# A change to a kernel

A Trainium2 kernel in raw Bass. Each change is traced through the code before it is run; then its result is given, and at the end why.

## The inputs

From the reference program:

~~~python
kernel_name = 'mk_hybrid_d1_jaxref_r8_423da1'
~~~

The reference program's inputs, by name, type and shape:

~~~text
L0_attn_a_x: float32 [8, 512, 128]
L0_attn_a_WQ: float32 [16, 8, 128]
L0_attn_a_WK: float32 [16, 8, 128]
L0_attn_a_WV: float32 [16, 8, 128]
L0_attn_a_WO: float32 [16, 128, 8]
L0_attn_b_W_q: float32 [128, 128]
L0_attn_b_W_k: float32 [128, 128]
L0_attn_b_W_v: float32 [128, 128]
L0_attn_b_W_o: float32 [128, 128]
L0_ffn_W_r: float32 [128, 128]
L0_ffn_W_k: float32 [128, 128]
L0_ffn_W_v: float32 [128, 128]
L0_ffn_mu_r: float32 [128]
L0_ffn_mu_k: float32 [128]
~~~

## The kernel

This version passes the check below.

~~~python
from contextlib import ExitStack
import concourse.bass as bass
from concourse import mybir
F32 = mybir.dt.float32
BF16 = mybir.dt.bfloat16
ALU = mybir.AluOpType
ACT = mybir.ActivationFunctionType
AX = mybir.AxisListType
P = 128
BATCH, SEQ, DM = 8, 512, 128
HEADS, DH = 16, 8
LAYERS = 2
UNITS = LAYERS * BATCH
TILES = SEQ // P
GROUPS, GH = 4, 4
SLOTS = GROUPS
PARTS = 3
Q_TERMS = [0, 0, 0, 1, 1, 2]
K_TERMS = [0, 1, 2, 0, 1, 0]
TERM_RUNS = [(0, 0, 3, 0, 0), (0, 3, 2, 1, 0), (0, 5, 1, 2, 0), (1, 0, 3, 0, 1), (1, 3, 2, 0, 1), (1, 5, 1, 0, 0)]
TERM_ROWS = DH * len(Q_TERMS)
AUG_ROWS = TERM_ROWS + PARTS
HALF = 64
OW = 32
EPS = 1e-5
MASKED = -3.0e38
TWO_ONES = 1.0 + 0x3F80 / 2.0 ** 23
P1_UNITS = 12
P2_UNITS = 12
RING = 3
P1_LIST = [(0, [0, 2]), (0, [1, 3]), (1, [0, 2]), (1, [1, 3])] + [(2, [j]) for j in range(4)] + [(3, [j]) for j in range(4)]
P2_LIST = [(0, [j]) for j in (1, 0, 3, 2)] + [(1, [j]) for j in (1, 0, 3, 2)] + [(2, [1, 3]), (2, [0, 2]), (3, [1, 3]), (3, [0, 2])]
P2_UP_TO = [4, 8, 10, 12]
P_OFF = [0, 512, 896, 1152]
P_LEN = 1280
STEPS = P1_UNITS
PV_AT = {2: 0, 5: 1, 8: 2, 10: 3}
MASK_AT = {3: 0, 7: 1, 9: 2, 11: 3}
ROUNDS = [
    [(1, "xn_t", 1, 0), (2, "attn_t", -2, 0), (4, "max_t", -1, 3), (5, "oproj", -2, 0), (8, "qproj", 1, 0),
     (10, "kproj", 1, 0)],
    [(3, "fx_t", -2, 0), (5, "max_t", 0, 0), (8, "fk", -2, 0), (10, "fr", -2, 0)],
    [(4, "max_t", 0, 1), (7, "fv", -2, 0)],
    [(1, "onat", -1, 0), (3, "max_t", 0, 2), (5, "onat", -1, 1), (7, "onat", -1, 2), (9, "onat", -1, 3),
     (11, "vproj", 1, 0)],
]
PER_UNIT = {"attn_t": 1, "max_t": 4, "oproj": 1, "xn_t": 1, "qproj": 1, "kproj": 1, "fx_t": 1, "fk": 1,
            "fr": 1, "onat": 4, "fv": 1, "vproj": 1}
FIRST_BODY, LOOP_FROM, LOOP_TO, LAST_BODY = -2, 3, UNITS - 2, UNITS + 1
def active(v):
    return not isinstance(v, int) or 0 <= v < UNITS
def turned(v):
    return not isinstance(v, int) or v > 0
def layer_of(v):
    return v // BATCH if isinstance(v, int) else (v >> 3).with_bounds(min_val=0, max_val=LAYERS - 1)
def max_group(u, s):
    return (u, s - 1) if s >= 1 else (u - 1, 3)
def pass2_group(u, s):
    return (u, s - 2) if s >= 2 else (u - 1, s + 2)
def pv_group(u, s):
    return (u, 0) if s == 3 else (u - 1, s + 1)
def build(nc, x_d, w_d, wf_d, mu_d, rope_d, out_d):
    with ExitStack() as ctx:
        def sb(name, shape, dt=F32):
            return ctx.enter_context(nc.sbuf_tensor(name, shape, dt))
        def ps(name, shape):
            return ctx.enter_context(nc.psum_tensor(name, shape, F32))
        def sem(name):
            return ctx.enter_context(nc.semaphore(name))
        x_sb = sb("x_sb", [P, UNITS * SEQ])
        w_all = sb("w_all", [P, LAYERS * 4 * DM])
        w_qkv = sb("w_qkv", [P, 3 * DM])
        w_o = sb("w_o", [P, DM])
        w_ffn = sb("w_ffn", [P, 3 * DM])
        mu = sb("mu", [P, 2])
        rope = sb("rope", [P, LAYERS * 2 * 2 * SEQ])
        ident = sb("ident", [P, P])
        ident_b = sb("ident_b", [P, P], BF16)
        causal = sb("causal", [P, GH * P], BF16)
        eps_t = sb("eps_t", [P, TILES])
        mhalf = sb("mhalf", [P, TILES])
        zero_t = sb("zero_t", [P, TILES])
        bn = [sb(f"bn{i}", [P, TILES, 6]) for i in range(2)]
        mv = [sb(f"mv{i}", [P, TILES, 2]) for i in range(2)]
        ve = [sb(f"ve{i}", [P, TILES]) for i in range(2)]
        rstd = [sb(f"rstd{i}", [P, TILES]) for i in range(2)]
        nmean = [sb(f"nmean{i}", [P, TILES]) for i in range(2)]
        nbias = [sb(f"nbias{i}", [P, TILES]) for i in range(2)]
        xn = [sb(f"xn{i}", [P, SEQ]) for i in range(2)]
        xn_t = sb("xn_t", [P, SEQ])
        qk = sb("qk", [P, 2 * SEQ])
        qk_sw = sb("qk_sw", [P, 2 * SEQ])
        qk_rot = sb("qk_rot", [P, 2 * SEQ])
        qk_rest = sb("qk_rest", [P, 2 * SEQ])
        parts = sb("parts", [P, PARTS, 2, SEQ], BF16)
        aug = sb("aug", [P, 2, HEADS // 2, SEQ], BF16)
        v_nat = sb("v_nat", [P, TILES, HEADS, DH])
        v_aug = sb("v_aug", [P, TILES, HEADS, OW])
        nmax = [sb(f"nmax{i}", [P, TILES, 2, 2]) for i in range(2)]
        nmax_r = sb("nmax_r", [P, TILES, 2, 2])
        nmax_p = sb("nmax_p", [P, TILES, 2, 2, PARTS], BF16)
        nmax_t = sb("nmax_t", [2 * PARTS * 2, SEQ], BF16)
        probs = [sb(f"probs{i}", [P, GH, P_LEN]) for i in range(2)]
        o_t = sb("o_t", [P, GROUPS, SEQ])
        rsum = sb("rsum", [P, TILES, HEADS])
        attn = sb("attn", [P, TILES, HEADS, DH])
        attn_t = sb("attn_t", [P, SEQ])
        x_mid = sb("x_mid", [P, SEQ])
        fx = sb("fx", [P, 1 + SEQ])
        fd = sb("fd", [P, SEQ])
        f_xk = sb("f_xk", [P, SEQ])
        f_xr = sb("f_xr", [P, SEQ])
        k_relu = sb("k_relu", [P, SEQ])
        k_sq = sb("k_sq", [P, SEQ])
        gate = sb("gate", [P, SEQ])
        gate1 = sb("gate1", [P, SEQ])
        gated = sb("gated", [P, SEQ])
        terms_d = nc.dram_tensor("terms", (2, len(Q_TERMS), P, SEQ), BF16).ap()
        p1 = ps("p1", [P, RING, 512])
        p2 = ps("p2", [P, RING, 512])
        pv = ps("pv", [P, 512])
        shared = ps("shared", [P, 512])
        shared_b = shared[:, :].bitcast(BF16)
        x_in = [sem(f"x_in{i}") for i in range(3)]
        w_all_in, const_in, rope_in = sem("w_all_in"), sem("const_in"), sem("rope_in")
        setup = sem("setup")
        zeroed = sem("zeroed")
        x_ready = sem("x_ready")
        w_in, wo_in, swap_in = sem("w_in"), sem("wo_in"), sem("swap_in")
        aug_in = [sem(f"aug_in{g}") for g in range(GROUPS)]
        terms_out = sem("terms_out")
        max_in = [sem(f"max_in{g}") for g in range(GROUPS)]
        made = {n: sem(f"made_{n}") for n in PER_UNIT}
        taken = {n: sem(f"taken_{n}") for n in PER_UNIT}
        ln_stat = [sem(f"ln_stat{i}") for i in range(2)]
        ln_mv = [sem(f"ln_mv{i}") for i in range(2)]
        ln_ve = [sem(f"ln_ve{i}") for i in range(2)]
        ln_rstd = [sem(f"ln_rstd{i}") for i in range(2)]
        ln_nmean = [sem(f"ln_nmean{i}") for i in range(2)]
        ln_bias = [sem(f"ln_bias{i}") for i in range(2)]
        ln_done = [sem(f"ln_done{i}") for i in range(2)]
        rope_c, rope_s, rope_done = sem("rope_c"), sem("rope_s"), sem("rope_done")
        part0, rest0, part1, part2 = sem("part0"), sem("rest0"), sem("part1"), sem("part2")
        v_copied = sem("v_copied")
        p1_full, p1_max = sem("p1_full"), sem("p1_max")
        max_p = sem("max_p")
        p2_full, exp_done, mask_done = sem("p2_full"), sem("exp_done"), sem("mask_done")
        pv_full, o_out = sem("pv_full"), sem("o_out")
        rsum_done = sem("rsum_done")
        f_diff, f_xk_done, f_xr_done, sq_done = sem("f_diff"), sem("f_xk_done"), sem("f_xr_done"), sem("sq_done")
        gate_done, gated_done = sem("gate_done"), sem("gated_done")
        out_done = sem("out_done")
        SETUP = 13
        block = ctx.enter_context(nc.Block())
        def due(eng, count):
            if isinstance(count, int):
                return max(count, 0)
            value = eng.to_reg(count)
            eng.wait_ge(setup, SETUP)
            return value
        def x_at(v):
            if isinstance(v, int):
                return x_sb[:, (v % UNITS) * SEQ:(v % UNITS + 1) * SEQ]
            return x_sb[:, bass.ds((v % UNITS) * SEQ, SEQ)]
        def rope_table(v, k, side=None):
            first, n = (0, 2 * SEQ) if side is None else (side * SEQ, SEQ)
            return rope[:, bass.ds(layer_of(v) * (4 * SEQ) + (k * 2 * SEQ + first), n)]
        def bank_before(u, s, step):
            order = [(ss, st, n, du, k) for ss in range(SLOTS) for st, n, du, k in ROUNDS[ss]]
            at = [(ss, st) for ss, st, *_ in order].index((s, step))
            for back in range(1, 3 * len(order)):
                i = at - back
                body = i // len(order)
                _, _, n, du, k = order[i % len(order)]
                v = u + (body + du)
                if isinstance(v, int) and v < 0 and u + body < FIRST_BODY:
                    return None
                if active(v):
                    return taken[n], v * PER_UNIT[n] + (k + 1)
            return None
        def run(eng, body):
            for u in range(FIRST_BODY, LOOP_FROM):
                body(u)
            with eng.Fori(LOOP_FROM, LOOP_TO) as u:
                body(u)
            for u in range(LOOP_TO, LAST_BODY + 1):
                body(u)
        @block.sync
        def _(sp):
            xr = x_d.rearrange("b (t p) d -> b p t d", p=P)
            def load_x(b, s):
                sp.dma_start(x_sb[:, b * SEQ:(b + 1) * SEQ].rearrange("p (t d) -> p t d", d=DM), xr[b]).then_inc(s, 16)
            load_x(0, x_in[0])
            sp.dma_start(w_all[:, :], w_d).then_inc(w_all_in, 16)
            sp.dma_start(w_ffn[:, :], wf_d).then_inc(const_in, 16)
            sp.dma_start(mu[:, :], mu_d).then_inc(const_in, 16)
            load_x(1, x_in[1])
            sp.wait_ge(w_all_in, 16)
            sp.wait_ge(setup, SETUP)
            def load_w(v):
                if not active(v):
                    return
                sp.wait_ge(made["vproj"], due(sp, v))
                layer = layer_of(v)
                sp.dma_start(w_qkv[:, :], w_all[:, bass.ds(layer * (4 * DM), 3 * DM)]).then_inc(w_in, 16)
            def load_wo(v):
                if not active(v):
                    return
                sp.wait_ge(made["oproj"], due(sp, v))
                layer = layer_of(v)
                sp.dma_start(w_o[:, :], w_all[:, bass.ds(layer * (4 * DM) + 3 * DM, DM)]).then_inc(wo_in, 16)
            def swap(v):
                if not active(v) or not turned(v):
                    return
                sp.wait_ge(taken["qproj"], due(sp, v + 1))
                sp.wait_ge(taken["kproj"], due(sp, v + 1))
                sp.wait_ge(rope_s, due(sp, v - 1))
                for k in range(2):
                    a, b = slice(k * HALF, (k + 1) * HALF), slice((1 - k) * HALF, (2 - k) * HALF)
                    sp.dma_start(qk_sw[a, :], qk[b, :]).then_inc(swap_in, 16)
            def send_terms(v):
                if not active(v):
                    return
                sp.wait_ge(part0, due(sp, (v + 1) * 2))
                sp.wait_ge(part1, due(sp, (v + 1) * 2))
                sp.wait_ge(part2, due(sp, (v + 1) * 2))
                for g in range(GROUPS):
                    sp.wait_ge(aug_in[g], due(sp, v * 32))
                for side, t0, n, part, step in TERM_RUNS:
                    src = parts[:, part, side, :].unsqueeze(1).broadcast_to([P, n, SEQ]) if step == 0 \
                        else parts[:, part:part + n, side, :]
                    sp.dma_start(terms_d[side, t0:t0 + n].rearrange("t p n -> p t n"), src).then_inc(terms_out, 16)
            def fetch_terms(v, g):
                if not active(v):
                    return
                sp.wait_ge(terms_out, due(sp, (v + 1) * (16 * len(TERM_RUNS))))
                sp.wait_ge(p2_full, due(sp, (v - 1) * (P2_UNITS * GROUPS) + P2_UNITS * (g + 1)))
                src = terms_d.rearrange("s t (d par pair) n -> par (t d) s pair n", par=2, d=DH)
                for par in range(2):
                    sp.dma_start(aug[HALF * par:HALF * par + TERM_ROWS, :, 2 * g:2 * g + 2, :],
                                 src[par][:, :, 2 * g:2 * g + 2, :]).then_inc(aug_in[g], 16)
            def put_max(v, g):
                if not active(v):
                    return
                sp.wait_ge(taken["max_t"], due(sp, v * 4 + (g + 1)))
                for par in range(2):
                    row = HALF * par + TERM_ROWS
                    for jj in range(2):
                        src = nmax_t[6 * par + 3 * jj:6 * par + 3 * jj + PARTS, :]
                        sp.dma_start(aug[row:row + PARTS, 0, 2 * g + jj, :], src).then_inc(max_in[g], 16)
            def body(u):
                if isinstance(u, int) and u == -1:
                    sp.dma_start(rope[:, 4 * SEQ:8 * SEQ], rope_d).then_inc(rope_in, 16)
                    for b in range(2, BATCH):
                        load_x(b, x_in[2])
                fetch_terms(u, 1)
                put_max(u - 1, 3)
                swap(u + 1)
                fetch_terms(u, 2)
                put_max(u, 0)
                load_wo(u - 1)
                fetch_terms(u, 3)
                put_max(u, 1)
                send_terms(u + 1)
                put_max(u, 2)
                fetch_terms(u + 1, 0)
                load_w(u + 2)
            run(sp, body)
            orr = out_d.rearrange("b (t p) d -> b p t d", p=P)
            for b in range(BATCH):
                sp.wait_ge(x_ready, 2 * BATCH + b + 1)
                sp.dma_start(orr[b], x_sb[:, b * SEQ:(b + 1) * SEQ].rearrange("p (t d) -> p t d", d=DM)).then_inc(out_done, 16)
            sp.wait_ge(out_done, 16 * BATCH)
        @block.tensor
        def _(pe):
            pe.wait_ge(setup, SETUP)
            pe.wait_ge(const_in, 32)
            def pass1(u, g, i):
                if not active(u):
                    return
                if i == 0:
                    pe.wait_ge(aug_in[g], due(pe, (u + 1) * 32))
                n = GROUPS * P1_UNITS
                pe.wait_ge(p1_max, due(pe, u * n + (P1_UNITS * g + i - RING + 1)))
                bank = i % RING
                qt, heads = P1_LIST[i]
                length = (qt + 1) * P
                out = p1[:, bank, 0:len(heads) * length].rearrange("p (h k) -> p h k", h=len(heads))
                pe.matmul(out[:, :, qt * P:length], ident_b[:, :],
                          causal[:, 0:len(heads) * P].rearrange("p (h k) -> p h k", h=len(heads)),
                          start=True, stop=False, skip_group_check=True)
                for n_, j in enumerate(heads):
                    row, pair = HALF * (j % 2), 2 * g + j // 2
                    last = pe.matmul(out[:, n_, :], aug[row:row + TERM_ROWS, 0, pair, qt * P:(qt + 1) * P],
                                     aug[row:row + TERM_ROWS, 1, pair, 0:length],
                                     start=False, stop=True, skip_group_check=True)
                last.then_inc(p1_full, 1)
            def pass2(v, g, i):
                if not active(v):
                    return
                if i == 0:
                    pe.wait_ge(max_in[g], due(pe, (v + 1) * (16 * 4)))
                n = GROUPS * P2_UNITS
                pe.wait_ge(exp_done, due(pe, v * n + (P2_UNITS * g + i - RING + 1)))
                kt, heads = P2_LIST[i]
                width = SEQ - kt * P
                for m, j in enumerate(heads):
                    row, pair = HALF * (j % 2), 2 * g + j // 2
                    last = pe.matmul(p2[:, i % RING, m * width:(m + 1) * width],
                                     aug[row:row + AUG_ROWS, 1, pair, kt * P:(kt + 1) * P],
                                     aug[row:row + AUG_ROWS, 0, pair, kt * P:SEQ], start=True, stop=True)
                last.then_inc(p2_full, 1)
            def times_v(v, g, kt):
                if not active(v):
                    return
                if kt == 0:
                    if isinstance(v, int):
                        pe.wait_ge(o_out, due(pe, v * 4 + g))
                pe.wait_ge(mask_done, due(pe, v * 16 + (4 * g + kt + 1)))
                for j in range(GH):
                    last = pe.matmul(pv[OW * j:OW * (j + 1), kt * P:SEQ], v_aug[:, kt, GH * g + j, :],
                                     probs[g % 2][:, j, P_OFF[kt]:P_OFF[kt] + SEQ - kt * P],
                                     start=(kt == 0), stop=(kt == TILES - 1), tile_position=(0, OW * j))
                if kt == TILES - 1:
                    last.then_inc(pv_full, 1)
            def tile_t(i):
                return slice(i * P, (i + 1) * P)
            def shared_round(u, s, step, name, dv, k):
                v = u + dv
                if not active(v):
                    return
                before = bank_before(u, s, step)
                if name == "xn_t":
                    pe.wait_ge(ln_done[0], due(pe, (v + 1) * TILES))
                    if before:
                        pe.wait_ge(before[0], due(pe, before[1]))
                    for t in range(TILES):
                        last = pe.transpose(shared[:, tile_t(t)], xn[0][:, tile_t(t)], ident[:, :])
                elif name in ("qproj", "kproj"):
                    if name == "qproj":
                        pe.wait_ge(taken["xn_t"], due(pe, v + 1))
                        pe.wait_ge(w_in, due(pe, (v + 1) * 16))
                    w = 0 if name == "qproj" else 1
                    if before:
                        pe.wait_ge(before[0], due(pe, before[1]))
                    last = pe.matmul(shared[:, :], w_qkv[:, tile_t(w)], xn_t[:, :], start=True, stop=True)
                elif name == "vproj":
                    if before:
                        pe.wait_ge(before[0], due(pe, before[1]))
                    for t in range(TILES):
                        last = pe.matmul(shared[:, tile_t(t)], xn_t[:, tile_t(t)], w_qkv[:, tile_t(2)], start=True, stop=True)
                elif name == "max_t":
                    pe.wait_ge(max_p, due(pe, v * 16 + (4 * k + 4)))
                    if before:
                        pe.wait_ge(before[0], due(pe, before[1]))
                    for t in range(TILES):
                        last = pe.transpose(shared_b[0:4 * PARTS, tile_t(t)],
                                            nmax_p[:, t, :, :, :].rearrange("p a b k -> p (a b k)"), ident_b[:, :])
                elif name == "onat":
                    if k == 0:
                        pe.wait_ge(o_out, due(pe, v * 4 + 4))
                    if before:
                        pe.wait_ge(before[0], due(pe, before[1]))
                    for g in range(GROUPS):
                        last = pe.transpose(shared[:, tile_t(g)], o_t[:, g, tile_t(k)], ident[:, :])
                elif name == "attn_t":
                    if before:
                        pe.wait_ge(before[0], due(pe, before[1]))
                    for t in range(TILES):
                        last = pe.transpose(shared[:, tile_t(t)], attn[:, t, :, :].rearrange("p h d -> p (h d)"), ident[:, :])
                elif name == "oproj":
                    pe.wait_ge(taken["attn_t"], due(pe, v + 1))
                    pe.wait_ge(wo_in, due(pe, (v + 1) * 16))
                    if before:
                        pe.wait_ge(before[0], due(pe, before[1]))
                    for t in range(TILES):
                        last = pe.matmul(shared[:, tile_t(t)], attn_t[:, tile_t(t)], w_o[:, :], start=True, stop=True)
                elif name == "fx_t":
                    pe.wait_ge(ln_done[1], due(pe, (v + 1) * TILES))
                    if before:
                        pe.wait_ge(before[0], due(pe, before[1]))
                    for t in range(TILES):
                        last = pe.transpose(shared[:, tile_t(t)], xn[1][:, tile_t(t)], ident[:, :])
                elif name == "fk":
                    pe.wait_ge(f_xk_done, due(pe, v + 1))
                    if before:
                        pe.wait_ge(before[0], due(pe, before[1]))
                    last = pe.matmul(shared[:, :], w_ffn[:, tile_t(1)], f_xk[:, :], start=True, stop=True)
                elif name == "fr":
                    pe.wait_ge(f_xr_done, due(pe, v + 1))
                    if before:
                        pe.wait_ge(before[0], due(pe, before[1]))
                    for t in range(TILES):
                        last = pe.matmul(shared[:, tile_t(t)], f_xr[:, tile_t(t)], w_ffn[:, tile_t(0)], start=True, stop=True)
                elif name == "fv":
                    pe.wait_ge(sq_done, due(pe, v + 1))
                    if before:
                        pe.wait_ge(before[0], due(pe, before[1]))
                    for t in range(TILES):
                        last = pe.matmul(shared[:, tile_t(t)], k_sq[:, tile_t(t)], w_ffn[:, tile_t(2)], start=True, stop=True)
                last.then_inc(made[name], 1)
            def body(u):
                for s in range(SLOTS):
                    for i in range(STEPS):
                        pass1(u, s, i)
                        pass2(*pass2_group(u, s), i)
                        if i in PV_AT:
                            times_v(*pv_group(u, s), PV_AT[i])
                        for step, name, dv, k in ROUNDS[s]:
                            if step == i:
                                shared_round(u, s, step, name, dv, k)
            run(pe, body)
        @block.scalar
        def _(act):
            act.wait_ge(setup, SETUP)
            def exps(v, g, i):
                if not active(v):
                    return
                if i == 0:
                    act.wait_ge(pv_full, due(act, v * 4 + (g - 1)))
                act.wait_ge(p2_full, due(act, v * (GROUPS * P2_UNITS) + (P2_UNITS * g + i + 1)))
                kt, heads = P2_LIST[i]
                width = SEQ - kt * P
                src = p2[:, i % RING, 0:len(heads) * width].rearrange("p (h q) -> p h q", h=len(heads))
                dst = probs[g % 2][:, heads[0]:heads[-1] + 1:2, P_OFF[kt]:P_OFF[kt] + width]
                act.activation(dst, src, ACT.Exp).then_inc(exp_done, 1)
            def out_copy(v, g):
                if not active(v):
                    return
                act.wait_ge(made["onat"], due(act, v * 4))
                act.wait_ge(pv_full, due(act, v * 4 + (g + 1)))
                act.copy(o_t[:, g, :], pv[:, :]).then_inc(o_out, 1)
            def take(v, name, k):
                if not active(v) or name in ("onat", "oproj", "fv"):
                    return
                if name == "xn_t":
                    act.wait_ge(made["vproj"], due(act, v))
                    act.wait_ge(made["xn_t"], due(act, v + 1))
                    act.copy(xn_t[:, :], shared[:, :]).then_inc(taken[name], 1)
                elif name in ("qproj", "kproj"):
                    side = 0 if name == "qproj" else 1
                    act.wait_ge(swap_in, due(act, (v - 1) * 32))
                    act.wait_ge(rope_c, due(act, v * 2))
                    act.wait_ge(made[name], due(act, v + 1))
                    act.copy(qk[:, side * SEQ:(side + 1) * SEQ], shared[:, :]).then_inc(taken[name], 1)
                elif name == "vproj":
                    act.wait_ge(v_copied, due(act, v * 4))
                    act.wait_ge(made[name], due(act, v + 1))
                    act.copy(v_nat[:, :, :, :].rearrange("p t h d -> p (t h d)"), shared[:, :]).then_inc(taken[name], 1)
                elif name == "max_t":
                    w, k0 = (v, k - 1) if k else (v - 1, 3)
                    if active(w):
                        act.wait_ge(max_in[k0], due(act, (w + 1) * (16 * 4)))
                    act.wait_ge(made[name], due(act, v * 4 + (k + 1)))
                    act.copy(nmax_t[:, :], shared_b[0:4 * PARTS, 0:SEQ]).then_inc(taken[name], 1)
                elif name == "attn_t":
                    act.wait_ge(made["oproj"], due(act, v))
                    act.wait_ge(made[name], due(act, v + 1))
                    act.copy(attn_t[:, :], shared[:, :]).then_inc(taken[name], 1)
                elif name == "fx_t":
                    act.wait_ge(f_xk_done, due(act, v))
                    act.wait_ge(f_xr_done, due(act, v))
                    act.wait_ge(made[name], due(act, v + 1))
                    act.copy(fx[:, 1:1 + SEQ], shared[:, :]).then_inc(taken[name], 1)
                elif name == "fk":
                    act.wait_ge(sq_done, due(act, v))
                    act.wait_ge(made[name], due(act, v + 1))
                    act.activation(k_relu[:, :], shared[:, :], ACT.Relu).then_inc(taken[name], 1)
                elif name == "fr":
                    act.wait_ge(gate_done, due(act, v))
                    act.wait_ge(made[name], due(act, v + 1))
                    act.activation(gate[:, :], shared[:, :], ACT.Tanh, scale=0.5).then_inc(taken[name], 1)
            def normalise(v, which, x, t):
                if not active(v):
                    return
                if t == 0:
                    act.wait_ge(ln_rstd[which], due(act, v + 1))
                    act.wait_ge(ln_bias[which], due(act, v + 1))
                    act.wait_ge(made["xn_t" if which == 0 else "fx_t"], due(act, v))
                act.activation(xn[which][:, t * P:(t + 1) * P], x[:, t * P:(t + 1) * P], ACT.Identity,
                               scale=rstd[which][:, t:t + 1], bias=nbias[which][:, t:t + 1]).then_inc(ln_done[which], 1)
            def cast_part(v, k, side):
                if not active(v):
                    return
                half = slice(side * SEQ, (side + 1) * SEQ)
                if k == 0:
                    act.wait_ge(terms_out, due(act, v * (16 * len(TERM_RUNS))))
                    if turned(v):
                        act.wait_ge(rope_done, due(act, v))
                    else:
                        act.wait_ge(rope_c, 2)
                    act.copy(parts[:, 0, side, :], qk_rot[:, half]).then_inc(part0, 1)
                else:
                    act.wait_ge(rest0, due(act, v * 2 + (side + 1)))
                    act.copy(parts[:, 1, side, :], qk_rest[:, half]).then_inc(part1, 1)
            def body(u):
                for s in range(SLOTS):
                    for i in range(STEPS):
                        if i == 11:
                            out_copy(*pv_group(u, s))
                        exps(*pass2_group(u, s), i)
                        for step, name, dv, k in ROUNDS[s]:
                            if step == i:
                                take(u + dv, name, k)
                        if (s, i) in ((0, 10), (0, 11), (1, 0), (1, 1)):
                            normalise(u - 2, 1, x_mid, (i + 2) % STEPS)
                        if (s, i) in ((1, 11), (2, 1)):
                            cast_part(u + 1, 0, s - 1)
                        if s == 2 and i in (5, 7):
                            cast_part(u + 1, 1, i // 2 - 2)
                        if s == 3 and 4 <= i < 4 + TILES and active(u + 2):
                            normalise(u + 2, 0, x_at(u + 2), i - 4)
            run(act, body)
        @block.vector
        def _(dve):
            dve.memset(fx[:, 0:1], 0.0).then_inc(setup, 1)
            dve.memset(eps_t[:, :], EPS).then_inc(setup, 1)
            dve.memset(mhalf[:, :], -0.5).then_inc(setup, 1)
            dve.memset(zero_t[:, :], 0.0).then_inc(setup, 1)
            dve.memset(rope[:, 0:SEQ], DH ** -0.5).then_inc(setup, 1)
            dve.memset(rope[:, SEQ:2 * SEQ], 1.0).then_inc(setup, 1)
            for par in range(2):
                ones = slice(HALF * par + HALF // 2, HALF * (par + 1))
                dve.memset(aug[ones, 1, :, :].rearrange("p a n -> p (a n)").bitcast(F32), TWO_ONES).then_inc(setup, 1)
            dve.wait_ge(x_in[0], 16)
            dve.sem_inc(x_ready, BATCH)
            dve.wait_ge(setup, SETUP)
            def row_max(u, g, i):
                if not active(u):
                    return
                if i == 0:
                    w, g0 = (u, g - 2) if g >= 2 else (u - 1, g + 2)
                    if active(w):
                        dve.wait_ge(max_p, due(dve, w * 16 + (4 * g0 + 3)))
                dve.wait_ge(p1_full, due(dve, u * (GROUPS * P1_UNITS) + (P1_UNITS * g + i + 1)))
                qt, heads = P1_LIST[i]
                length = (qt + 1) * P
                src = p1[:, i % RING, 0:len(heads) * length].rearrange("p (h k) -> p h k", h=len(heads))
                jj, par = heads[0] // 2, heads[0] % 2
                if len(heads) == 2:
                    dst = nmax[g % 2][:, qt, par, :]
                else:
                    dst = nmax[g % 2][:, qt, par, jj:jj + 1]
                dve.tensor_reduce(dst, src, AX.X, ALU.max, negate=True).then_inc(p1_max, 1)
            def stats(v, which, x, t):
                if not active(v):
                    return
                if t == 0:
                    dve.wait_ge(ln_bias[which], due(dve, v))
                dve.bn_stats(bn[which][:, t, :], x[:, t * P:(t + 1) * P]).then_inc(ln_stat[which], 1)
            def mean_var(v, which):
                if not active(v):
                    return
                dve.wait_ge(ln_stat[which], due(dve, (v + 1) * TILES))
                for t in range(TILES):
                    last = dve.bn_aggr(mv[which][:, t, :], bn[which][:, t, :])
                last.then_inc(ln_mv[which], 1)
            def first_stats(v, t):
                if not active(v):
                    return
                if t == 0:
                    if isinstance(v, int) and v < 3:
                        dve.wait_ge(x_in[v], 16 if v < 2 else 16 * (BATCH - 2))
                    dve.wait_ge(x_ready, due(dve, v + 1))
                stats(v, 0, x_at(v), t)
            def divide(v, k):
                if not active(v):
                    return
                if k == 0:
                    dve.wait_ge(made["attn_t"], due(dve, v))
                dve.wait_ge(made["onat"], due(dve, v * 4 + (k + 1)))
                o = shared[:, :].rearrange("p (h c) -> p h c", c=OW)
                dve.reciprocal(rsum[:, k, :], o[:, :, DH]).then_inc(rsum_done, 1)
                dve.wait_ge(rsum_done, due(dve, v * 4 + (k + 1)))
                dve.tensor_tensor(attn[:, k, :, :], o[:, :, 0:DH],
                                  rsum[:, k, :].unsqueeze(2).broadcast_to([P, HEADS, DH]), ALU.mult)\
                    .then_inc(taken["onat"], 1)
            def add_attn(v):
                if not active(v):
                    return
                dve.wait_ge(made["oproj"], due(dve, v + 1))
                dve.wait_ge(x_ready, due(dve, v + BATCH))
                dve.tensor_tensor(x_mid[:, :], shared[:, :], x_at(v), ALU.add).then_inc(taken["oproj"], 1)
            def rotate_cos(v, side):
                if not active(v):
                    return
                if isinstance(v, int) and v == 2:
                    dve.wait_ge(rope_in, 16)
                half = slice(side * SEQ, (side + 1) * SEQ)
                dve.wait_ge(part0, due(dve, v * 2))
                dve.wait_ge(rest0, due(dve, v * 2))
                dve.wait_ge(taken["kproj" if side else "qproj"], due(dve, v + 1))
                dve.tensor_tensor(qk_rot[:, half], qk[:, half], rope_table(v, 0, side), ALU.mult).then_inc(rope_c, 1)
            def shift_diff(v):
                if not active(v):
                    return
                dve.wait_ge(f_xk_done, due(dve, v))
                dve.wait_ge(f_xr_done, due(dve, v))
                dve.wait_ge(taken["fx_t"], due(dve, v + 1))
                dve.tensor_tensor(fd[:, :], fx[:, 1:1 + SEQ], fx[:, 0:SEQ], ALU.subtract).then_inc(f_diff, 1)
            def mix(v, k):
                if not active(v):
                    return
                dst, done, reader = ((f_xr, f_xr_done, "fr"), (f_xk, f_xk_done, "fk"))[k]
                dve.wait_ge(made[reader], due(dve, v))
                dve.wait_ge(f_diff, due(dve, v + 1))
                dve.scalar_tensor_tensor(out=dst[:, :], in0=fd[:, :], scalar=mu[:, k:k + 1], in1=fx[:, 0:SEQ],
                                         op0=ALU.mult, op1=ALU.add).then_inc(done, 1)
            def open_gate(v):
                if not active(v):
                    return
                dve.wait_ge(taken["fr"], due(dve, v + 1))
                dve.tensor_scalar(gate1[:, :], gate[:, :], 0.5, 0.5, ALU.mult, ALU.add).then_inc(gate_done, 1)
            def use_gate(v):
                if not active(v):
                    return
                dve.wait_ge(x_ready, due(dve, BATCH + v))
                dve.wait_ge(gate_done, due(dve, v + 1))
                dve.wait_ge(made["fv"], due(dve, v + 1))
                dve.tensor_tensor(gated[:, :], shared[:, :], gate1[:, :], ALU.mult).then_inc(taken["fv"], 1)
            def body(u):
                for s in range(SLOTS):
                    for i in range(STEPS):
                        row_max(u, s, i)
                        for step, name, dv, k in ROUNDS[s]:
                            if step == i and name == "onat":
                                divide(u + dv, k)
                        if s == 1 and i in (0, 1):
                            rotate_cos(u + 1, i)
                        if s == 0 and i == 5:
                            add_attn(u - 2)
                        if s == 0 and i in (6, 7) and active(u - 2):
                            if i == 6:
                                dve.wait_ge(taken["oproj"], due(dve, (u - 2) + 1))
                            stats(u - 2, 1, x_mid, 2 * i - 12)
                            stats(u - 2, 1, x_mid, 2 * i - 11)
                        if s == 0 and i == 7:
                            mean_var(u - 2, 1)
                        if s == 1 and i == 4:
                            shift_diff(u - 2)
                        if s == 1 and i == 5:
                            mix(u - 2, 1)
                        if s == 1 and i == 7:
                            mix(u - 2, 0)
                        if s == 1 and i == 11:
                            open_gate(u - 2)
                        if s == 2 and i == 8:
                            use_gate(u - 2)
                        if s == 2 and 2 <= i < 2 + TILES:
                            first_stats(u + 2, i - 2)
                        if s == 2 and i == 6:
                            mean_var(u + 2, 0)
            run(dve, body)
        @block.gpsimd
        def _(pool):
            pool.memset(ident[:, :], 0.0).then_inc(zeroed, 1)
            pool.memset(ident_b[:, :], 0.0).then_inc(zeroed, 1)
            pool.memset(causal[:, :], 0.0).then_inc(zeroed, 1)
            pool.memset(v_aug[:, :, :, :], 1.0).then_inc(setup, 1)
            pool.memset(rope[:, 2 * SEQ:4 * SEQ], 0.0).then_inc(setup, 1)
            pool.wait_ge(zeroed, 3)
            pool.affine_select(out=ident[:, :], in_=ident[:, :], compare_op=ALU.not_equal, fill=1.0, base=0,
                               pattern=[[-1, P]], channel_multiplier=1).then_inc(setup, 1)
            pool.affine_select(out=ident_b[:, :], in_=ident_b[:, :], compare_op=ALU.not_equal, fill=1.0, base=0,
                               pattern=[[-1, P]], channel_multiplier=1).then_inc(setup, 1)
            pool.affine_select(out=causal[:, :].rearrange("p (h k) -> p h k", h=GH),
                               in_=causal[:, :].rearrange("p (h k) -> p h k", h=GH), compare_op=ALU.is_ge,
                               fill=MASKED, base=0, pattern=[[0, GH], [-1, P]], channel_multiplier=1)\
                .then_inc(setup, 1)
            pool.wait_ge(setup, SETUP)
            def copy(out, in_):
                return pool.tensor_copy(out, in_)
            def split_max(v, g):
                if not active(v):
                    return
                src, at = nmax[g % 2], v * 16 + 4 * g
                w, g0 = (v, g - 1) if g else (v - 1, 3)
                if active(w):
                    pool.wait_ge(made["max_t"], due(pool, w * 4 + (g0 + 1)))
                pool.wait_ge(p1_max, due(pool, v * (GROUPS * P1_UNITS) + P1_UNITS * (g + 1)))
                copy(nmax_p[:, :, :, :, 0], src[:, :, :, :]).then_inc(max_p, 1)
                pool.wait_ge(max_p, due(pool, at + 1))
                pool.tensor_tensor(nmax_r[:, :, :, :], src[:, :, :, :], nmax_p[:, :, :, :, 0], ALU.subtract).then_inc(max_p, 1)
                pool.wait_ge(max_p, due(pool, at + 2))
                copy(nmax_p[:, :, :, :, 1], nmax_r[:, :, :, :]).then_inc(max_p, 1)
                pool.wait_ge(max_p, due(pool, at + 3))
                pool.tensor_tensor(nmax_p[:, :, :, :, 2], nmax_r[:, :, :, :], nmax_p[:, :, :, :, 1], ALU.subtract)\
                    .then_inc(max_p, 1)
            def mask(v, g, kt):
                if not active(v):
                    return
                pool.wait_ge(exp_done, due(pool, v * (GROUPS * P2_UNITS) + (P2_UNITS * g + P2_UP_TO[kt])))
                blk = probs[g % 2][:, :, P_OFF[kt]:P_OFF[kt] + P]
                pool.affine_select(out=blk, in_=blk, compare_op=ALU.is_ge, fill=0.0, base=0,
                                   pattern=[[0, GH], [1, P]], channel_multiplier=-1).then_inc(mask_done, 1)
            def place_v(v, g):
                if not active(v):
                    return
                pool.wait_ge(taken["vproj"], due(pool, v + 1))
                pool.wait_ge(pv_full, due(pool, (v - 1) * 4 + (g + 1)))
                copy(v_aug[:, :, GH * g:GH * (g + 1), 0:DH], v_nat[:, :, GH * g:GH * (g + 1), :]).then_inc(v_copied, 1)
            def inv_std(v, which):
                if not active(v):
                    return
                pool.wait_ge(ln_done[which], due(pool, v * TILES))
                pool.wait_ge(ln_mv[which], due(pool, v + 1))
                pool.tensor_tensor(ve[which][:, :], mv[which][:, :, 1], eps_t[:, :], ALU.add).then_inc(ln_ve[which], 1)
                pool.wait_ge(ln_ve[which], due(pool, v + 1))
                pool.tensor_tensor(rstd[which][:, :], ve[which][:, :], mhalf[:, :], ALU.pow).then_inc(ln_rstd[which], 1)
                pool.tensor_tensor(nmean[which][:, :], zero_t[:, :], mv[which][:, :, 0], ALU.subtract).then_inc(ln_nmean[which], 1)
                pool.wait_ge(ln_rstd[which], due(pool, v + 1))
                pool.wait_ge(ln_nmean[which], due(pool, v + 1))
                pool.tensor_tensor(nbias[which][:, :], nmean[which][:, :], rstd[which][:, :], ALU.mult).then_inc(ln_bias[which], 1)
            def rotate(v, step):
                if not active(v) or not turned(v):
                    return
                if isinstance(v, int) and v == 2:
                    pool.wait_ge(rope_in, 16)
                if step == 1:
                    pool.wait_ge(part2, due(pool, v * 2))
                    pool.wait_ge(swap_in, due(pool, v * 32))
                    pool.tensor_tensor(qk_rest[:, :], qk_sw[:, :], rope_table(v, 1), ALU.mult).then_inc(rope_s, 1)
                else:
                    pool.wait_ge(rope_c, due(pool, (v + 1) * 2))
                    pool.wait_ge(rope_s, due(pool, v))
                    pool.tensor_tensor(qk_rot[:, :], qk_rot[:, :], qk_rest[:, :], ALU.add).then_inc(rope_done, 1)
            def rest(v, k, side):
                if not active(v):
                    return
                half = slice(side * SEQ, (side + 1) * SEQ)
                pool.wait_ge((part0, part1)[k], due(pool, v * 2 + (side + 1)))
                if k == 0:
                    pool.tensor_tensor(qk_rest[:, half], qk_rot[:, half], parts[:, 0, side, :], ALU.subtract).then_inc(rest0, 1)
                else:
                    pool.tensor_tensor(parts[:, 2, side, :], qk_rest[:, half], parts[:, 1, side, :],
                                       ALU.subtract).then_inc(part2, 1)
            def add_ffn(v):
                if not active(v):
                    return
                pool.wait_ge(taken["fv"], due(pool, v + 1))
                pool.tensor_tensor(x_at(v + BATCH), gated[:, :], x_mid[:, :], ALU.add).then_inc(x_ready, 1)
            def square(v):
                if not active(v):
                    return
                pool.wait_ge(made["fv"], due(pool, v))
                pool.wait_ge(taken["fk"], due(pool, v + 1))
                pool.tensor_tensor(k_sq[:, :], k_relu[:, :], k_relu[:, :], ALU.mult).then_inc(sq_done, 1)
            def body(u):
                for s in range(SLOTS):
                    for i in range(STEPS):
                        if i == 0:
                            split_max(*max_group(u, s))
                        if i == 1:
                            place_v(u, s)
                        if i in MASK_AT:
                            mask(*pass2_group(u, s), MASK_AT[i])
                        if s == 0:
                            if i == 8:
                                inv_std(u - 2, 1)
                        if s == 1:
                            if i == 3:
                                rotate(u + 1, 1)
                            if i == 6:
                                rotate(u + 1, 2)
                        if s == 2:
                            if i == 1:
                                square(u - 2)
                            if i in (1, 3):
                                rest(u + 1, 0, i // 2)
                            if i in (6, 8):
                                rest(u + 1, 1, i // 2 - 3)
                        if s == 3:
                            if i == 2:
                                add_ffn(u - 2)
                            if i == 1:
                                inv_std(u + 2, 0)
            run(pool, body)
def kernel(**inputs):
    import numpy as np
    import concourse.bacc as bacc
    from concourse.bass_utils import run_bass_kernel_spmd
    a = {k: np.asarray(v) for k, v in inputs.items()}
    def cols(*mats):
        return np.ascontiguousarray(np.concatenate(mats, axis=1))
    def per_head(w):
        return w.reshape(DM, DM).T
    d_of = np.array([0, 2, 4, 6, 1, 3, 5, 7])
    order = np.array([(2 * pair + par) * DH + d for d in d_of for par in range(2) for pair in range(HEADS // 2)])
    w = cols(per_head(a["L0_attn_a_WQ"])[:, order], per_head(a["L0_attn_a_WK"])[:, order], per_head(a["L0_attn_a_WV"]),
             a["L0_attn_a_WO"].transpose(0, 2, 1).reshape(DM, DM),
             a["L0_attn_b_W_q"].T[:, order], a["L0_attn_b_W_k"].T[:, order], a["L0_attn_b_W_v"].T, a["L0_attn_b_W_o"].T)
    wf = cols(a["L0_ffn_W_r"].T, a["L0_ffn_W_k"].T, a["L0_ffn_W_v"].T)
    mu = np.ascontiguousarray(np.stack([a["L0_ffn_mu_r"], a["L0_ffn_mu_k"]], axis=1))
    inv_freq = (1.0 / 10000.0 ** (np.arange(0, DH, 2, dtype=np.float32) / np.float32(DH))).astype(np.float32)
    angle = (np.arange(SEQ, dtype=np.float32)[:, None] * inv_freq[None, :]).astype(np.float32)
    d = d_of[np.arange(P) // HEADS]
    cos = np.cos(angle.astype(np.float64)).T[d // 2]
    sin = np.sin(angle.astype(np.float64)).T[d // 2] * np.where(d % 2 == 0, -1.0, 1.0)[:, None]
    scale = DM ** -0.5
    rope = np.concatenate([cos * scale, cos, sin * scale, sin], axis=1).astype(np.float32)
    arrays = {"x": np.ascontiguousarray(a["L0_attn_a_x"]), "w": w, "wf": wf, "mu": mu, "rope": rope}
    nc = bacc.Bacc("TRN2", target_bir_lowering=False, num_devices=1)
    args = [nc.dram_tensor(f"in_{n}", arr.shape, mybir.dt.from_np(arr.dtype), kind="ExternalInput").ap()
            for n, arr in arrays.items()]
    out = nc.dram_tensor("out", (BATCH, SEQ, DM), F32, kind="ExternalOutput").ap()
    build(nc, *args, out)
    r = run_bass_kernel_spmd(nc, [{f"in_{n}": arr for n, arr in arrays.items()}], core_ids=[0])
    return r.results[0]["out"]
~~~

## The check

Each version is built for the chip and then run in the instruction-level simulator with its race detector on. The run must end, and the outputs must be finite and agree with the reference within bounds. A version can fail by a data race, a semaphore race, a deadlock, NaN or inf, wrong values, a read of memory that it has not written, or a refusal by the build. The simulator fills memory that was never written with NaN and refuses most reads of bytes that still belong to an earlier tile. The race detector takes semaphore waits and drains, with what follows from them, as order. Queue order serves between TensorE's matmuls and transposes, except in the row-tile case below; on another engine it does not order a compute instruction's write after an earlier compute instruction's read, whatever the distance. It also counts as data races, when nothing orders them, two engines on one PSUM bank and 32-partition quadrant, reads included; two matmuls from different row tiles of one tiling mode into one bank and quadrant; and two Pool instructions in which different Q7 cores both read or both write the same 16 partitions, the cores being counted from each operand's start partition. A wait on an engine's compute instruction covers its earlier compute instructions. Most reads of SBUF or PSUM bytes last written under another tensor's name are refused, padding included.

## Change 1, to the kernel above

~~~diff
--- before.py
+++ after.py
@@ -24,7 +24,8 @@
 OW = 32
 EPS = 1e-5
 MASKED = -3.0e38
-TWO_ONES = 1.0 + 0x3F80 / 2.0 ** 23
+TWO_MINUS_ONES = -(1.0 + 0xBF80 / 2.0 ** 23)
+LOWEST = -3.4e38
 P1_UNITS = 12
 P2_UNITS = 12
 RING = 3
@@ -76,7 +77,8 @@
         rope = sb("rope", [P, LAYERS * 2 * 2 * SEQ])
         ident = sb("ident", [P, P])
         ident_b = sb("ident_b", [P, P], BF16)
-        causal = sb("causal", [P, GH * P], BF16)
+        causal = sb("causal", [P, SEQ])
+        spill = sb("spill", [P, 2, TILES, GH])
         eps_t = sb("eps_t", [P, TILES])
         mhalf = sb("mhalf", [P, TILES])
         zero_t = sb("zero_t", [P, TILES])
@@ -96,7 +98,7 @@
         aug = sb("aug", [P, 2, HEADS // 2, SEQ], BF16)
         v_nat = sb("v_nat", [P, TILES, HEADS, DH])
         v_aug = sb("v_aug", [P, TILES, HEADS, OW])
-        nmax = [sb(f"nmax{i}", [P, TILES, 2, 2]) for i in range(2)]
+        rmax = [sb(f"rmax{i}", [P, TILES, 2, 2]) for i in range(2)]
         nmax_r = sb("nmax_r", [P, TILES, 2, 2])
         nmax_p = sb("nmax_p", [P, TILES, 2, 2, PARTS], BF16)
         nmax_t = sb("nmax_t", [2 * PARTS * 2, SEQ], BF16)
@@ -286,14 +288,10 @@
                 qt, heads = P1_LIST[i]
                 length = (qt + 1) * P
                 out = p1[:, bank, 0:len(heads) * length].rearrange("p (h k) -> p h k", h=len(heads))
-                pe.matmul(out[:, :, qt * P:length], ident_b[:, :],
-                          causal[:, 0:len(heads) * P].rearrange("p (h k) -> p h k", h=len(heads)),
-                          start=True, stop=False, skip_group_check=True)
                 for n_, j in enumerate(heads):
                     row, pair = HALF * (j % 2), 2 * g + j // 2
                     last = pe.matmul(out[:, n_, :], aug[row:row + TERM_ROWS, 0, pair, qt * P:(qt + 1) * P],
-                                     aug[row:row + TERM_ROWS, 1, pair, 0:length],
-                                     start=False, stop=True, skip_group_check=True)
+                                     aug[row:row + TERM_ROWS, 1, pair, 0:length], start=True, stop=True)
                 last.then_inc(p1_full, 1)
             def pass2(v, g, i):
                 if not active(v):
@@ -521,7 +519,7 @@
             dve.memset(rope[:, SEQ:2 * SEQ], 1.0).then_inc(setup, 1)
             for par in range(2):
                 ones = slice(HALF * par + HALF // 2, HALF * (par + 1))
-                dve.memset(aug[ones, 1, :, :].rearrange("p a n -> p (a n)").bitcast(F32), TWO_ONES).then_inc(setup, 1)
+                dve.memset(aug[ones, 1, :, :].rearrange("p a n -> p (a n)").bitcast(F32), TWO_MINUS_ONES).then_inc(setup, 1)
             dve.wait_ge(x_in[0], 16)
             dve.sem_inc(x_ready, BATCH)
             dve.wait_ge(setup, SETUP)
@@ -535,13 +533,13 @@
                 dve.wait_ge(p1_full, due(dve, u * (GROUPS * P1_UNITS) + (P1_UNITS * g + i + 1)))
                 qt, heads = P1_LIST[i]
                 length = (qt + 1) * P
-                src = p1[:, i % RING, 0:len(heads) * length].rearrange("p (h k) -> p h k", h=len(heads))
-                jj, par = heads[0] // 2, heads[0] % 2
-                if len(heads) == 2:
-                    dst = nmax[g % 2][:, qt, par, :]
-                else:
-                    dst = nmax[g % 2][:, qt, par, jj:jj + 1]
-                dve.tensor_reduce(dst, src, AX.X, ALU.max, negate=True).then_inc(p1_max, 1)
+                for n_, j in enumerate(heads):
+                    last = dve.tensor_tensor_reduce(out=spill[:, g % 2, qt, j:j + 1].broadcast_to([P, length]),
+                                                    in0=p1[:, i % RING, n_ * length:(n_ + 1) * length],
+                                                    in1=causal[:, SEQ - length:SEQ], scale=1.0, scalar=LOWEST,
+                                                    op0=ALU.add, op1=ALU.max,
+                                                    accum_out=rmax[g % 2][:, qt, j % 2, j // 2:j // 2 + 1])
+                last.then_inc(p1_max, 1)
             def stats(v, which, x, t):
                 if not active(v):
                     return
@@ -663,17 +661,15 @@
                                pattern=[[-1, P]], channel_multiplier=1).then_inc(setup, 1)
             pool.affine_select(out=ident_b[:, :], in_=ident_b[:, :], compare_op=ALU.not_equal, fill=1.0, base=0,
                                pattern=[[-1, P]], channel_multiplier=1).then_inc(setup, 1)
-            pool.affine_select(out=causal[:, :].rearrange("p (h k) -> p h k", h=GH),
-                               in_=causal[:, :].rearrange("p (h k) -> p h k", h=GH), compare_op=ALU.is_ge,
-                               fill=MASKED, base=0, pattern=[[0, GH], [-1, P]], channel_multiplier=1)\
-                .then_inc(setup, 1)
+            pool.affine_select(out=causal[:, SEQ - P:SEQ], in_=causal[:, SEQ - P:SEQ], compare_op=ALU.is_ge,
+                               fill=MASKED, base=0, pattern=[[-1, P]], channel_multiplier=1).then_inc(setup, 1)
             pool.wait_ge(setup, SETUP)
             def copy(out, in_):
                 return pool.tensor_copy(out, in_)
             def split_max(v, g):
                 if not active(v):
                     return
-                src, at = nmax[g % 2], v * 16 + 4 * g
+                src, at = rmax[g % 2], v * 16 + 4 * g
                 w, g0 = (v, g - 1) if g else (v - 1, 3)
                 if active(w):
                     pool.wait_ge(made["max_t"], due(pool, w * 4 + (g0 + 1)))
~~~

### Trace

1. Hunks in order.
- `TWO_ONES` becomes `TWO_MINUS_ONES`, and `LOWEST = -3.4e38` is new.
- `causal` goes from bf16 [P, 512] to fp32 [P, 512]; `spill` fp32 [P, 2, 4, 4] is new.
- `nmax` is renamed `rmax`, same shape.
- `pass1` loses the identity-by-causal matmul; each head's matmul becomes `start=True, stop=True` in bank `i % RING` of `p1`.
- The `aug` memset takes the new constant.
- `row_max` drops one negated `tensor_reduce` for one `tensor_tensor_reduce` per head, with one `p1_max` increment on the last.
- The Pool causal select touches only columns 384..511.
- `split_max` reads `rmax`.

2. Does the constant hold two bf16 minus ones? 1.0 + 0xBF80/2^23 has exponent field 127 and mantissa 0x00BF80, so the bits are 0x3F80BF80. Negated they are 0xBF80BF80, which is bf16 -1.0 twice, and the value is exact in fp32. The memset covers rows 32..63 and 96..127 of `aug` side 1. Terms later overwrite up to row 47 (111), leaving 48..50 and 112..114 for the augmented rows.

3. Sign: previously the stored quantity was -max and the key rows were +1. Now `rmax` holds +max, its three bf16 parts go through `nmax_t` into `aug[row:row + PARTS, 0, ...]`, and `pass2` multiplies them by -1. The exponent argument is still score minus max. `split_max` takes residuals by subtraction, whatever the sign. No other reader of the maxima is printed.

4. Mask columns. For qt=0, length 128, `causal[:, 384:512]` is the diagonal block alone. For qt=1, length 256, `causal[:, 256:512]` is 128 zeros and then the block. For qt=3 it is the whole tile. The block always lands on keys qt*P..length, where the removed matmul put it. The select keeps p - k >= 0 and fills -3.0e38 elsewhere, as before. The zeros in columns 0..383 come from `pool.memset(causal[:, :], 0.0)`, so no unwritten byte is read.

5. Is that mask visible to the Vector engine, a new reader? The memset increments `zeroed`; Pool waits for 3 before the selects, which increment `setup`. Count of `setup`: Vector 4 + 2 + 2 = 8, Pool 2 + 3 = 5, total 13 = `SETUP`. `dve.wait_ge(setup, SETUP)` stands before `run(dve, body)`, so both the memset and the select are ordered before the first `row_max`.

6. Finite arithmetic: -3.0e38 plus a score of ordinary size stays finite, and `LOWEST` is above -3.4028e38. Each row has its diagonal key unmasked, so the max is a true score. Adding 0 leaves scores exact, and scale 1.0 does nothing.

7. PSUM in `pass1`. Unit 0 has qt 0, heads [0, 2]: two matmuls to columns 0..127 and 128..255 of bank 0, each with first_mm. The second clears the bank's bits. The Trainium skill's PSUM page says first_mm clears bits and not data, so the first head's finished scores remain; neither head accumulates further. Unit 2, heads [0, 2], fills 512 columns, exactly the bank.

Do different row tiles meet in one bank? Heads [0, 2] both start at row 0 and [1, 3] both at row 64, so a unit has one row tile. Unit 0 and unit 3 share bank 0 with rows 0 and 64: at i=3 the wait is `p1_max` >= 1, which follows Vector's reading of unit 0 and therefore its matmul's completion. At i=4 (bank 1, head 0) the wait is 2, and at i=11 it is 9, unit 8's release of bank 2. For g=1, i=0 the wait is 10, which covers unit 9 in bank 0. The pattern carries across groups because 12 is a multiple of 3.

8. One `p1_max` increment per unit, although two instructions may read. `last.then_inc` sits on the second; a wait on an engine's compute instruction covers its earlier compute instructions. So the bank is not refilled under the first head's read, and totals stay 12 per group, agreeing with the waits of `pass1` and `split_max`.

9. Operand legality. `in0` is PSUM fp32, `in1` SBUF fp32: one PSUM tensor input, which the PSUM page permits. With one SBUF input the two-quadrant hang does not arise. `out` is [P, 1] broadcast to [P, length], so every element writes one fp32 word of `spill` in SBUF; the access pattern still counts `length` writes, as the exact write count demands. The repeated address inside one instruction holds throwaway data that nothing reads. `accum_out` is [P, 1] fp32. All three tensors have shape [P, length].

10. `rmax` layout: heads [0, 2] at qt write `[qt, 0, 0]` and `[qt, 0, 1]`; heads [1, 3] write `[qt, 1, 0]` and `[qt, 1, 1]`; single heads 0..3 write j % 2, j // 2. All 16 slots are written per group, in the old order.

11. Could `spill` or `rmax` be overwritten unordered? Slot (g % 2, qt, j) is written once per group, so repeats are two groups apart. At g=2, i=0 Vector waits `max_p` >= 16u + 3. Pool's increments of group 0 come after its wait on `p1_max` for all 12 units, so group 0's writes are complete, and increment 3 follows the subtract, the last reader of `rmax`. For g=0 of unit u the wait names unit u-1, group 2. Units 0, g=0 and 1 are first writes. Both buffers are therefore ordered even without trusting Vector queue order.

12. Removed work: the identity matmul had no wait of its own. `ident_b` is still read by `max_t`. `pass1` keeps its `aug_in` and `p1_max` waits. No wait count changed, so no new cycle appears.

13. Space: `causal` grows by 1024 bytes and `spill` by 128. The large tiles add to roughly 191 thousand bytes per partition, against about 212992 usable.

14. Weighing: the sign flip, the mask window, the bank protocol and the counts all close. The riskiest new access is the step-0 write to `spill`, whose cross-group reuse is closed by `dve.wait_ge(max_p, due(dve, w * 16 + (4 * g0 + 3)))`. What remains is whether the builder accepts the broadcast output and how it reads the `scalar` seed, which the Trainium skill does not say. The forecast is a pass.

Verdict before the run: it passes the check (chance of passing: 84 in 100).

### Result

The version was refused by the build.

~~~text
AssertionError: ISA TENSOR_TENSOR_REDUCE_ADD_MAX output 0 (spill): the access pattern [[32, 128], [0, 128]] ([step, count] pairs, steps in elements) names some elements more than once. No semaphore wait can go between two writes of one instruction, and bass does not define which of them stays (an accumulating DMA loses additions). Name each element once, or split the instruction into several, each waiting for the one before to complete.
  line 651, in _: run(dve, body)
  line 185, in run: body(u)
  line 622, in body: row_max(u, s, i)
  line 537, in row_max: last = dve.tensor_tensor_reduce(out=spill[:, g % 2, qt, j:j + 1].broadcast_to([P, length]),
~~~

## Trying a fix

The message refuses output 0 of the first reduction, unit 0 with qt 0. Its pairs are [32, 128], one `spill` row of 2*4*4 words on 128 partitions, and [0, 128], the step of 0 that `.broadcast_to([P, length])` gives at length 128. Change 1 added that output; steps 9 and 14 saw the repeated address and wrongly took it as harmless. Every later unit uses the same line. The repair needs `length` distinct elements, ordered before reuse. Distinct fp32 slots for two groups would need 2*4*(128+256+384+512) words, 40960 bytes, while roughly 22 thousand remain. The scores' own PSUM words are distinct, fp32 and dead after this read, and `p1_max` already guards the bank's refill. Writing there makes `spill` unnecessary.

~~~diff
--- before.py
+++ after.py
@@ -79,5 +79,4 @@
         ident_b = sb("ident_b", [P, P], BF16)
         causal = sb("causal", [P, SEQ])
-        spill = sb("spill", [P, 2, TILES, GH])
         eps_t = sb("eps_t", [P, TILES])
         mhalf = sb("mhalf", [P, TILES])
@@ -535,5 +534,5 @@
                 length = (qt + 1) * P
                 for n_, j in enumerate(heads):
-                    last = dve.tensor_tensor_reduce(out=spill[:, g % 2, qt, j:j + 1].broadcast_to([P, length]),
+                    last = dve.tensor_tensor_reduce(out=p1[:, i % RING, n_ * length:(n_ + 1) * length],
                                                     in0=p1[:, i % RING, n_ * length:(n_ + 1) * length],
                                                     in1=causal[:, SEQ - length:SEQ], scale=1.0, scalar=LOWEST,
~~~

Output and `in0` now have the same pattern, each word named once, and two heads use disjoint columns. The `p1_full` wait orders the write after the matmuls; the `p1_max` wait orders the next matmul after both reductions. The overwrite with `start=True` ignores the leftover sums. No count changes and SBUF shrinks by 128 bytes. The remaining risk is the in-place PSUM form, or how this instruction treats `scalar` and `accum_out`, which the refusal may have hidden. A pass is likely. Chance of passing: 83 in 100.

The patched version passed the check.

The run confirms that the build accepts an in-place PSUM output in `tensor_tensor_reduce` and that the values, races and waits hold in the simulator; the patched version was not run on a chip. The patch cures the fault for the check and adds no wait. It gives up the raw scores in `p1`, which nothing reads afterwards. A reused fp32 row of 512 words in SBUF, with a wait between uses, would be another place to mend.

## Why change 1 failed

The deciding rule comes from the message: an instruction's output must name each element once, since no wait can go between two writes of one instruction. That nothing reads `spill` plays no part in it. Before the change, each `tensor_reduce` wrote two distinct maxima or one into `nmax`, with no throwaway output, so its `dst` met the rule.

On a chip. The build refuses this version, so no program exists and nothing reaches a chip.

The trace in hindsight. Step 9 went wrong. It saw the fact, "every element writes one fp32 word of `spill`", and then dismissed it: "The repeated address inside one instruction holds throwaway data that nothing reads." It assumed that an output may repeat an address if its contents are unused, and checked only that the write count agreed. The other broadcasts in the kernel, such as that of `rsum` in `divide` and that of `parts` in `send_terms`, are all inputs. The Trainium skill's page on DMA states the same rule for a DMA destination: name each element once, while a source may repeat.

Step 11 ordered `spill` between groups, which leaves repeats inside one instruction untouched. Its premise that a slot "is written once per group" was false for `spill`: the one instruction of a group that names a slot writes it `length` times. Step 14 called the step-0 write the riskiest access, took a wait between groups as closing it, and left open whether the builder accepts the broadcast output; it still forecast a pass. The recounted numbers hold: 13 for `setup`, the `p1_max` waits, and 190812 bytes of SBUF per partition in the failing version. The patched version drops `spill` and its 128 bytes, and the order it relies on is that of `p1_full` and of `p1_max`, the latter of which steps 7 and 8 had traced rightly.

To carry over. When a change gives an instruction a new output, read its access pattern as [step, count] pairs and see that it names each element once. An output pattern that names an element twice, as a step of 0 with a count above 1 does, is refused by this build even if nobody reads the bytes.
